# A change to a kernel

A Trainium2 kernel in raw Bass. Each change is traced through the code before it is run; then its result is given, and at the end why.

## The inputs

From the reference program:

~~~python
kernel_name = 'mk_recurrent_d1_jaxref_r8_bffde0'
_drawn_inputs = setup_inputs
def setup_inputs(seed: int=0):
    np.random.seed(seed)
    _w = jnp.asarray
    def _L0_attn_setup():
        import jax, jax.numpy as jnp
        import numpy as np
        from jax.scipy.special import logsumexp
        B, L, E = (2, 128, 128)
        H, D = (8, 64)
        N_ITERS = 20
        key = jax.random.key(seed)
        ks = jax.random.split(key, 5)
        s_in = 1.0 / np.sqrt(E)
        s_out = 1.0 / np.sqrt(H * D)
        return {'x': jax.random.normal(ks[0], (B, L, E), jnp.float32), 'Wq': jax.random.normal(ks[1], (E, H * D), jnp.float32) * s_in, 'bq': jnp.zeros((H * D,), jnp.float32), 'Wk': jax.random.normal(ks[2], (E, H * D), jnp.float32) * s_in, 'bk': jnp.zeros((H * D,), jnp.float32), 'Wv': jax.random.normal(ks[3], (E, H * D), jnp.float32) * s_in, 'bv': jnp.zeros((H * D,), jnp.float32), 'Wo': jax.random.normal(ks[4], (H * D, E), jnp.float32) * s_out, 'bo': jnp.zeros((E,), jnp.float32)}
    _L0_attn_in = _L0_attn_setup()
    def _L0_ffn_setup():
        import jax, jax.numpy as jnp
        import numpy as np
        B, N, D = (4, 256, 128)
        SPARSITY = 0.01
        key = jax.random.key(seed)
        k1, k2, k3 = jax.random.split(key, 3)
        x = jax.random.normal(k1, (B, N, D), dtype=jnp.float32)
        spatial = jax.random.normal(k2, (D, D), dtype=jnp.float32) * 0.02
        freq = jnp.fft.fft(spatial, axis=-1)
        k = int(D * SPARSITY)
        mag = jnp.abs(freq)
        kth = jax.lax.top_k(mag, k)[0][:, -1:]
        w_sparse = jnp.where(mag >= kth, freq, 0.0 + 0j)
        bias = jax.random.normal(k3, (D,), dtype=jnp.float32) * 0.01
        return {'x': x, 'w_freq_real': jnp.real(w_sparse).astype(jnp.float32), 'w_freq_imag': jnp.imag(w_sparse).astype(jnp.float32), 'bias': bias}
    _L0_ffn_in = _L0_ffn_setup()
    _d = {'L0_attn_x': _L0_attn_in['x'], 'L0_attn_Wq': _L0_attn_in['Wq'], 'L0_attn_bq': _L0_attn_in['bq'], 'L0_attn_Wk': _L0_attn_in['Wk'], 'L0_attn_bk': _L0_attn_in['bk'], 'L0_attn_Wv': _L0_attn_in['Wv'], 'L0_attn_bv': _L0_attn_in['bv'], 'L0_attn_Wo': _L0_attn_in['Wo'], 'L0_attn_bo': _L0_attn_in['bo'], 'L0_ffn_w_freq_real': _L0_ffn_in['w_freq_real'], 'L0_ffn_w_freq_imag': _L0_ffn_in['w_freq_imag'], 'L0_ffn_bias': _L0_ffn_in['bias']}
    _x0 = _d['L0_attn_x']
    _d['L0_attn_x'] = jax.random.normal(jax.random.fold_in(jax.random.key(seed), 1), (2, 1024, 128), dtype=_x0.dtype)
    del _x0
    return _d
def setup_inputs(seed=0):
    import zlib
    import numpy as np
    out = dict(_drawn_inputs(seed))
    spreads = {'L0_attn_bq': (0.0, 0.8),
     'L0_attn_bk': (0.0, 0.8),
     'L0_attn_bv': (0.0, 0.342),
     'L0_attn_bo': (0.0, 0.351)}
    factors = {'L0_ffn_bias': 8.0}
    for name, (base, spread) in spreads.items():
        noise = np.random.default_rng([zlib.crc32(name.encode()), seed]).standard_normal(out[name].shape)
        drawn = base * np.exp(spread * noise) if base else spread * noise
        out[name] = jnp.asarray(drawn.astype(out[name].dtype))
    for name, factor in factors.items():
        out[name] = (out[name] * factor).astype(out[name].dtype)
    return out
~~~

## The kernel

This version passes the check below.

~~~python
from contextlib import ExitStack
import math
import concourse.bass as bass
from concourse import mybir
F32 = mybir.dt.float32
F16 = mybir.dt.float16
BF16 = mybir.dt.bfloat16
ACT = mybir.ActivationFunctionType
ALU = mybir.AluOpType
AX = mybir.AxisListType
P = 128
B, L, E = 2, 1024, 128
H, D = 8, 64
NT = L // P
NM = B * H
ITERS = 20
HALF = ITERS // 2
EPS = 1e-5
SCALE = 1.0 / math.sqrt(D)
SHIFT = 14 * math.log(2.0)
G = 4
GW = P // G
HALF_L = L // 2
A_ROW = D
def high_halves(ap):
    return ap.bitcast(BF16)[:, 1::2]
def gated_sinkhorn_attention(nc, a, q_hi, q_lo, k_hi, k_lo, v_dram, o_dram, g_dram, out):
    with ExitStack() as ctx:
        def sb(name, shape, dt=F32):
            return ctx.enter_context(nc.sbuf_tensor(name, shape, dt))
        def sem(name):
            return ctx.enter_context(nc.semaphore(name))
        k_jp = [sb(f"k_jp{s}", [P, NT, 2, L], F16) for s in range(3)]
        k_ip = [sb(f"k_ip{s}", [P, 2, NT, L], F16) for s in range(3)]
        q_main, q_ext = sb("q_main", [P, L], F16), sb("q_ext", [P, L], F16)
        k_main, k_ext = sb("k_main", [P, L], F16), sb("k_ext", [P, L], F16)
        vals = sb("vals", [P, NT * D])
        vals_bf = sb("vals_bf", [P, 3, NT * D], BF16)
        blocks = sb("blocks", [P, 2 * NT * GW])
        vec = {(s, side): sb(f"vec_{side}{s}", [P, NT * 3]) for s in range(3) for side in "uv"}
        ident = sb("ident", [P, P], F16)
        neg_max = sb("neg_max", [P, NT], F16)
        ps_mv = {r: ctx.enter_context(nc.psum_tensor(f"ps_{r}", [P, 512], F32)) for r in "XY"}
        ps_log = [ctx.enter_context(nc.psum_tensor(f"ps_log{i}", [P, 2, 512], F32)) for i in range(2)]
        ps_row = ctx.enter_context(nc.psum_tensor("ps_row", [P, 2, 512], F32))
        init, ident_zero = sem("init"), sem("ident_zero")
        qk_in, v_in, o_out = sem("qk_in"), sem("v_in"), sem("o_out")
        mv_done = {r: sem(f"mv_done_{r}") for r in "XY"}
        chain = {r: sem(f"chain_{r}") for r in "XY"}
        vec_ready = {r: sem(f"vec_ready_{r}") for r in "XY"}
        log_ready, rows_done = sem("log_ready"), sem("rows_done")
        max_ready, neg_ready, bias_ready = sem("max_ready"), sem("neg_ready"), sem("bias_ready")
        row_ps, row_ready = sem("row_ps"), sem("row_ready")
        turned = sem("turned")
        exp_done, lo_done = sem("exp_done"), sem("lo_done")
        v0_exp, v0_step, v0_ready = sem("v0_exp"), sem("v0_step"), sem("v0_ready")
        w_step, w_copied, w_ready = sem("w_step"), sem("w_copied"), sem("w_ready")
        av_mm, av_sum = sem("av_mm"), sem("av_sum")
        o_ready = sem("o_ready")
        x_in, c_in, w_in = [sem(f"x_in{b}") for b in range(B)], sem("c_in"), sem("w_in")
        qk_w_in = sem("qk_w_in")
        const_ready, ln_step, var_ready, std_ready = sem("const_ready"), sem("ln_step"), sem("var_ready"), sem("std_ready")
        w_mm, w_hi, w_out = sem("w_mm"), sem("w_hi"), sem("w_out")
        stored_first, stored, stored_v = sem("stored_first"), sem("stored"), [sem(f"stored_v{b}") for b in range(B)]
        v_mm, v_out, v_sum = sem("v_mm"), sem("v_out"), sem("v_sum")
        sig_done, g_done = sem("sig_done"), sem("g_done")
        e_in, e_ident = sem("e_in"), sem("e_ident")
        e_turned, e_copied = sem("e_turned"), sem("e_copied")
        e_mm, e_read = sem("e_mm"), sem("e_read")
        e_step, e_out, e_written = sem("e_step"), sem("e_out"), sem("e_written")
        block = ctx.enter_context(nc.Block())
        def o_stage(s):
            return k_ip[s][:, 0, 0, :].bitcast(F32)
        def k_stage(s, buf):
            width = P // 2
            at = (NT - 2 + buf) * width
            return k_ip[s][:, :, :, :].rearrange("p h t n -> p (h t) n").bitcast(F32)[:, :, at:at + width]
        def flat(k, dt=F32):
            names = "p t h n -> p (t h n)"
            return k[:, :, :, :].rearrange(names).bitcast(dt) if dt != F16 else k[:, :, :, :].rearrange(names)
        T = B * NT
        taken = [0]
        def piece(n):
            taken[0] += n
            return flat(k_ip[2])[:, taken[0] - n:taken[0]]
        i_x = flat(k_jp[0])[:, 0:T * E].rearrange("p (t e) -> p t e", e=E)
        i_sq = flat(k_jp[0])[:, T * E:2 * T * E].rearrange("p (t e) -> p t e", e=E)
        i_hl = {n: flat(k, F16).rearrange("p (h c t) -> p h c t", h=2, c=H // 2) for n, k in (("q", k_jp[1]), ("k", k_ip[1]))}
        i_v = flat(k_jp[2]).rearrange("p (t n) -> p t n", t=T)
        i_xT = piece(B * L)
        i_w = {"v": piece(H * D)}
        i_b = {"q": piece(H // 2), "k": piece(H // 2), "v": piece(H * D), "gate": piece(E)}
        i_y = piece(T * E).rearrange("p (t e) -> p t e", e=E)
        mean, var, rstd = piece(T), piece(T), piece(T)
        eps = piece(1)
        i_sig = flat(k_ip[2])[:, taken[0]:taken[0] + T * E].rearrange("p (t e) -> p t e", e=E)
        i_w["q"], i_w["k"] = piece(H * D), piece(H * D)
        w_re, w_im, d_cos, d_sin, neg_sin, a_re, a_im, gate_map, i_id = (piece(P) for _ in range(9))
        BANKS = 4
        def qk(pair, b):
            return [("qk", n, pair, 2 * b + c) for n in "qk" for c in range(2)]
        FIRST = [("turn", 0), ("turn", 1)] + qk(0, 0)
        MIDDLE = qk(1, 0) + qk(2, 0)
        LATER = [("turn", 2), ("turn", 3)] + qk(3, 0) + \
                [("fourier", 0), ("fourier", 1), ("fourier", 2)] + [i for pair in range(H // 2) for i in qk(pair, 1)] + \
                [("gate", c) for c in range(T // 4)]
        ITEMS = FIRST + MIDDLE + LATER
        def items_after(n):
            first = len(FIRST) + len(MIDDLE) + n + max(n - NT, 0)
            return range(first, first + (1 if n < NT else 2) if n < 2 * NT else len(ITEMS))
        def item_bank(i):
            return (ps_mv["X"][:, :], ps_row[:, 0, :], ps_mv["Y"][:, :], ps_row[:, 1, :])[i % BANKS]
        N_STORED = 16 * (2 * (B * H - 2) + 1)
        e_o = k_jp[1][:, :, :, :].rearrange("p t h n -> p (t h n)").bitcast(F32).rearrange("p (t n) -> p t n", t=B * NT)
        spare = k_ip[1][:, :, :, :].rearrange("p h t n -> p (h t n)").bitcast(F32)
        e_x, e_g, e_y = (spare[:, i * B * L:(i + 1) * B * L].rearrange("p (t e) -> p t e", e=E) for i in range(3))
        spare = spare[:, 3 * B * L:]
        e_wo, e_bo = spare[:, 0:H // 2 * E].rearrange("p (c e) -> p c e", e=E), spare[:, H // 2 * E:H // 2 * E + E]
        e_oT = spare[:, H // 2 * E + E:H // 2 * E + E + 2 * 512].rearrange("p (b n) -> p b n", b=2)
        e_id = spare[:, H // 2 * E + E + 2 * 512:H // 2 * E + E + 2 * 512 + P]
        UNITS = [[(t, c) for c in range(4)] for t in range(NT)] + [[(t, c) for c in range(3)] for t in range(NT, 2 * NT)] + \
                [[(t + i, 3) for i in range(4)] for t in (NT, NT + 4)]
        GROUP = [u // 4 for u in range(2 * NT)] + [4, 5]
        EARLY = 2 * NT
        def o_view(R):
            if isinstance(R, int) and R - 2 >= STORED:
                h = R - 2 - H
                return e_o[:, NT:2 * NT, h * D:(h + 1) * D]
            return None
        def vec3(s, side):
            return vec[s, side][:, :].rearrange("p (t c) -> p t c", c=3)
        def maxima(s, t):
            return vec3(slot(s + 1), "u")[:, t, 1]
        def vec_bf(s, side):
            return vec[s, side][:, :].bitcast(BF16).rearrange("p (t c two) -> p t c two", c=3, two=2)[:, :, :, 1]
        def slot(m_mod):
            return m_mod % 3
        def count(role, R, it, half):
            first = 2 * HALF * (R - 1) if role == "X" else 2 * HALF * R
            return first + 2 * it + half
        def role_slot(role, s):
            return slot(s + 2) if role == "X" else slot(s)
        def wait(eng, semaphore, value):
            if not isinstance(value, int) or value > 0:
                eng.wait_ge(semaphore, value)
        def rounds(eng, one_round):
            one_round(0, 0, False, True, True, False)
            one_round(1, 1, True, True, True, False)
            with eng.Fori(0, 4) as t:
                for c in range(3):
                    one_round(t * 3 + (2 + c), (2 + c) % 3, True, True, True, True)
            one_round(14, 14 % 3, True, True, True, True)
            one_round(15, 0, True, True, False, True)
            one_round(16, 1, True, False, False, True)
            one_round(17, 2, False, False, False, True)
        @block.tensor
        def _(pe):
            def product(role, R, s, it, half):
                n = count(role, R, it, half)
                ms = role_slot(role, s)
                wait(pe, vec_ready[role], n)
                if isinstance(it, int) and it == 0 and half == 0:
                    if role == "X":
                        pe.wait_ge(vec_ready["Y"], 2 * HALF * R)
                    else:
                        pe.wait_ge(v0_ready, NT * (R + 1))
                        pe.wait_ge(exp_done, 2 * NT * (R + 1))
                        pe.wait_ge(lo_done, NT * (R + 1) - 1)
                if isinstance(it, int) and it == 0 and half == 1 and role == "Y":
                    pe.wait_ge(turned, 16 * NT * (R + 1))
                w = vec_bf(ms, "v" if half == 0 else "u")
                for pair in range(NT // 2):
                    for h in range(2):
                        if isinstance(it, int) and (role, it, half, pair, h) == ("Y", 0, 0, NT // 2 - 1, 1):
                            pe.wait_ge(lo_done, NT * (R + 1))
                        for odd in range(2):
                            t = 2 * pair + odd
                            k = k_jp[ms][:, t, h, :] if half == 0 else k_ip[ms][:, h, t, :]
                            for run in range(2):
                                moving = k.rearrange("p (b c r q) -> p r c b q", c=2, r=2, q=GW)[:, run]
                                if odd:
                                    moving = moving[:, ::-1]
                                g = GW * (2 * odd + run)
                                last = nc.tensor.matmul(ps_mv[role][g:g + 3, :], w[:, t, :], moving,
                                                        start=(pair == 0 and h == 0), stop=(pair == NT // 2 - 1 and h == 1))
                last.then_inc(mv_done[role], 1)
            def row_logits(m, t):
                pe.wait_ge(qk_in, 112 * (m + 1))
                wait(pe, exp_done, 2 * NT * m)
                wait(pe, rows_done, NT * m + t)
                for f in range(2):
                    for buf, q in ((0, q_main[0:D, bass.ts(t, P)]), (1, q_ext[D:P, bass.ts(t + 1, P)])):
                        ins = nc.tensor.matmul(ps_log[buf][:, f, :], q, k_main[buf * D:(buf + 1) * D, f * HALF_L:(f + 1) * HALF_L],
                                               start=True, stop=True)
                        if f == 1:
                            ins.then_inc(log_ready, 1)
            def column_logits(m, t, buf):
                pe.wait_ge(row_ready, m + 1)
                if isinstance(m, int) and m == 1:
                    pe.wait_ge(v_out, 2)
                if not isinstance(t, int) or t >= 2:
                    pe.wait_ge(exp_done, 2 * (NT * m + t - 1))
                for f in range(2):
                    cols = slice(f * HALF_L, (f + 1) * HALF_L)
                    nc.tensor.matmul(ps_log[buf][:, f, :], k_main[:, bass.ts(t, P)], q_main[:, cols], start=True, stop=False)
                    last = nc.tensor.matmul(ps_log[buf][:, f, :], k_ext[0:A_ROW + 1, bass.ts(t, P)], q_ext[0:A_ROW + 1, cols],
                                            start=False, stop=True)
                last.then_inc(log_ready, 1)
            def shifts_as_row(m):
                pe.wait_ge(neg_ready, m + 1)
                for t in range(NT):
                    last = nc.tensor.matmul(ps_row[A_ROW:A_ROW + 1, t // 4, (t % 4) * P:(t % 4 + 1) * P], neg_max[:, t:t + 1],
                                            ident[:, :], start=True, stop=True)
                last.then_inc(row_ps, 1)
            def values(R, s, c):
                if c == 0:
                    pe.wait_ge(w_ready, R - 1)
                if c >= 2:
                    pe.wait_ge(av_sum, 4 * (R - 2) + c - 1)
                k = k_jp[slot(s + 1)]
                for i in range(2):
                    for t in range(NT):
                        for h in range(2):
                            last = nc.tensor.matmul(ps_row[:, c % 2, i * 3 * D:(i + 1) * 3 * D],
                                                    k[:, t, h, (2 * c + i) * P:(2 * c + i + 1) * P],
                                                    vals_bf[:, :, t * D:(t + 1) * D],
                                                    start=(t == 0 and h == 0), stop=(t == NT - 1 and h == 1))
                last.then_inc(av_mm, 1)
            def turn_heads(u):
                if u == 0:
                    pe.wait_ge(e_in, 16 * (STORED + 4))
                    pe.wait_ge(e_ident, 2)
                if u == EARLY:
                    pe.wait_ge(o_ready, NM)
                if u >= 2:
                    pe.wait_ge(e_copied, u - 1)
                for i, (t, c) in enumerate(UNITS[u]):
                    last = nc.tensor.transpose(ps_log[0][:, u % 2, i * P:(i + 1) * P], e_o[:, t, c * P:(c + 1) * P], e_id)
                last.then_inc(e_turned, 1)
            def heads_times_wo(u):
                c_out = GROUP[u]
                pe.wait_ge(e_copied, u + 1)
                if c_out >= 2:
                    pe.wait_ge(e_read, c_out - 1)
                for i, (t, c) in enumerate(UNITS[u]):
                    alone = u >= EARLY
                    last = nc.tensor.matmul(ps_log[1][:, c_out % 2, (t % 4) * P:(t % 4 + 1) * P], e_oT[:, u % 2, i * P:(i + 1) * P],
                                            e_wo[:, c, :], start=(alone or i == 0), stop=(alone or i == len(UNITS[u]) - 1))
                last.then_inc(e_mm, 1)
            def input_item(i):
                bank, item = item_bank(i), ITEMS[i]
                before = {"turn": -1, "gate": ITEMS.index(("fourier", 2)), "qk": ITEMS.index(("turn", item[-1])) if item[0] == "qk" else -1,
                          "fourier": i - 1 if item[1] == 2 else -1}[item[0]]
                if max(before, i - BANKS) >= 0:
                    pe.wait_ge(w_out, max(before, i - BANKS) + 1)
                if item[0] == "turn":
                    pe.wait_ge(ln_step, LN_STEPS * (item[1] + 1))
                    for j in range(4):
                        last = nc.tensor.transpose(bank[:, j * P:(j + 1) * P], i_x[:, 4 * item[1] + j, :], i_id)
                elif item[0] == "qk":
                    _, n, pair, c = item
                    last = nc.tensor.matmul(bank[:, :], i_w[n][:, pair * P:(pair + 1) * P], i_xT[:, c * 512:(c + 1) * 512], start=True, stop=True)
                elif item[0] == "fourier":
                    first, second = ((w_re, d_cos), (w_im, d_sin)), ((w_im, d_cos), (w_re, neg_sin))
                    (l0, r0), (l1, r1) = (first, second, ((a_re, d_cos), (a_im, neg_sin)))[item[1]]
                    nc.tensor.matmul(bank[:, 0:P], l0, r0, start=True, stop=False)
                    last = nc.tensor.matmul(bank[:, 0:P], l1, r1, start=False, stop=True)
                elif item[0] == "gate":
                    for j in range(4):
                        t = 4 * item[1] + j
                        last = nc.tensor.matmul(bank[:, j * P:(j + 1) * P], i_xT[:, t * P:(t + 1) * P], gate_map, start=True, stop=True)
                last.then_inc(w_mm, 1)
            def project_values(t, bank):
                pe.wait_ge(v_out, t + 1)
                nc.tensor.matmul(ps_row[:, bank, :], i_xT[:, bass.ts(t, P)], i_w["v"], start=True, stop=True).then_inc(v_mm, 1)
            pe.wait_ge(const_ready, 3)
            for i in range(len(FIRST)):
                if i == 2:
                    pe.wait_ge(qk_w_in, 16 * 4)
                input_item(i)
            for i in range(len(FIRST), len(FIRST) + len(MIDDLE)):
                input_item(i)
            pe.wait_ge(c_in, 64)
            pe.wait_ge(const_ready, 4)
            pe.wait_ge(w_in, 16 * 3)
            pe.wait_ge(init, INIT)
            for t in range(NT):
                if t % 2 == 0:
                    row_logits(0, t)
                for i in items_after(t):
                    input_item(i)
            shifts_as_row(0)
            for t in range(NT):
                column_logits(0, t, t % 2)
                for i in items_after(NT + t):
                    input_item(i)
            for i in items_after(2 * NT):
                input_item(i)
            pe.wait_ge(w_out, len(ITEMS))
            def one_round(R, s, has_x, has_y, builds, finishes):
                m = R + 1
                def step(it, after=lambda slot_no: None):
                    for half in range(2):
                        if has_y:
                            product("Y", R, s, it, half)
                        after(2 * half)
                        if has_x:
                            product("X", R, s, it, half)
                        after(2 * half + 1)
                rows_at = ROWS_AT if has_x else ROWS_AT_ALONE
                def between(it, n):
                    at = 4 * it + n
                    if finishes and at in VALUES_AT:
                        values(R, s, VALUES_AT.index(at))
                    if builds and at in rows_at:
                        row_logits(m, 2 * rows_at.index(at))
                    if builds and at == SHIFT_AT:
                        shifts_as_row(m)
                for it in range(BUILD_IT):
                    step(it, lambda n: between(it, n))
                if builds:
                    if isinstance(R, int) and R == 0:
                        for t in range(NT):
                            step(BUILD_IT + t, lambda n: project_values(2 * t + n // 2, n // 2) if n % 2 else
                                 column_logits(m, t, t % 2) if n == 0 else None)
                        return
                    with pe.Fori(0, NT // 2) as i:
                        for j in range(2):
                            step(i * 2 + (BUILD_IT + j), lambda n: column_logits(m, i * 2 + j, j) if n == 0 else None)
                elif has_y:
                    with pe.Fori(BUILD_IT, HALF) as it:
                        step(it)
                elif has_x:
                    def output_unit(it, n):
                        if n % 2 == 0:
                            u = 2 * (it - BUILD_IT) + n // 2
                            turn_heads(u)
                            if u:
                                heads_times_wo(u - 1)
                    for it in range(BUILD_IT, HALF):
                        step(it, lambda n: output_unit(it, n))
                    heads_times_wo(EARLY - 1)
            rounds(pe, one_round)
            for u in (EARLY, EARLY + 1):
                turn_heads(u)
            for u in (EARLY, EARLY + 1):
                heads_times_wo(u)
        @block.vector
        def _(dve):
            nc.vector.memset(k_ext[A_ROW:A_ROW + 1, :], 1.0).then_inc(init, 1)
            def factor(role, R, s, it, half):
                n = count(role, R, it, half)
                side = "u" if half == 0 else "v"
                ms = role_slot(role, s)
                v, bf = vec3(ms, side), vec_bf(ms, side)
                tiles = blocks[:, :].rearrange("p (c b r) -> p c b r", c=2, b=NT)
                low, high = slice(0, P // 2), slice(P // 2, P)
                done = CHAIN * n
                dve.wait_ge(mv_done[role], n + 1)
                nc.vector.transpose(blocks[:, :].rearrange("p (b r) -> p b r", r=GW), ps_mv[role][:, :].rearrange("p (b q) -> p b q", q=GW))\
                    .then_inc(chain[role], 1)
                dve.wait_ge(chain[role], done + 1)
                nc.vector.tensor_copy(tiles[low, 0, :, 3:6], tiles[high, 1, :, 0:3]).then_inc(chain[role], 1)
                nc.vector.tensor_copy(tiles[high, 0, :, 3:6], tiles[low, 1, :, 0:3]).then_inc(chain[role], 1)
                dve.wait_ge(chain[role], done + 3)
                nc.vector.reduce_sum(v[:, :, 1], tiles[:, 0, :, 0:6], axis=AX.X).then_inc(chain[role], 1)
                dve.wait_ge(chain[role], done + 4)
                nc.vector.reciprocal(v[:, :, 0], v[:, :, 1]).then_inc(chain[role], 1)
                dve.wait_ge(chain[role], done + 5)
                nc.vector.tensor_tensor(v[:, :, 1], v[:, :, 0], bf[:, :, 0], ALU.subtract).then_inc(chain[role], 1)
                dve.wait_ge(chain[role], done + 6)
                nc.vector.tensor_tensor(v[:, :, 2], v[:, :, 1], bf[:, :, 1], ALU.subtract).then_inc(vec_ready[role], 1)
            def row_max(m, s, t, buf):
                dve.wait_ge(log_ready, 2 * NT * m + t + 1)
                nc.vector.reduce_max(maxima(s, bass.ds(t, 1)), ps_log[buf][:, :, :], axis=AX.XY).then_inc(rows_done, 1)
            def negate_rows(m, s):
                dve.wait_ge(rows_done, NT * m + NT)
                nc.vector.tensor_scalar(neg_max[:, :], maxima(s, slice(None)), -1.0, None, ALU.mult).then_inc(neg_ready, 1)
            def column_max(m, s, t, buf):
                dve.wait_ge(log_ready, 2 * NT * m + NT + t + 1)
                nc.vector.reduce_max(maxima(s, bass.ts(t, 1)), ps_log[buf][:, :, :], axis=AX.XY).then_inc(max_ready, 1)
            def sum_values(R, s, c):
                o = o_stage(slot(s + 1)).rearrange("p (t d) -> p t d", d=D)
                dve.wait_ge(av_mm, 4 * (R - 2) + c + 1)
                nc.vector.reduce_sum(o[:, 2 * c:2 * c + 2, :],
                                     ps_row[:, c % 2, 0:6 * D].rearrange("p (i c d) -> p i d c", i=2, c=3),
                                     axis=AX.X).then_inc(av_sum, 1)
            e_steps = [0]
            def output_group(c):
                tiles = slice(4 * (c if c < 4 else c - 2), 4 * (c if c < 4 else c - 2) + 4)
                y = e_y[:, tiles, :]
                dve.wait_ge(e_mm, 4 * (c + 1) if c < 4 else EARLY + c - 3)
                more = e_bo.unsqueeze(1).broadcast_to([P, 4, E]) if c < 4 else y
                nc.vector.tensor_tensor(y, ps_log[1][:, c % 2, :].rearrange("p (t e) -> p t e", t=4), more, ALU.add).then_inc(e_read, 1)
                if c in (2, 3):
                    return
                dve.wait_ge(e_read, c + 1)
                e_steps[0] += 1
                nc.vector.tensor_tensor(y, y, e_g[:, tiles, :], ALU.mult).then_inc(e_step, 1)
                dve.wait_ge(e_step, e_steps[0])
                nc.vector.tensor_tensor(y, y, e_x[:, tiles, :], ALU.add).then_inc(e_out, 1)
            def one_round(R, s, has_x, has_y, builds, finishes):
                m = R + 1
                def step(it, after=lambda slot_no: None):
                    for half in range(2):
                        if has_y:
                            factor("Y", R, s, it, half)
                        after(2 * half)
                        if has_x:
                            factor("X", R, s, it, half)
                        after(2 * half + 1)
                rows_at = ROWS_AT if has_x else ROWS_AT_ALONE
                def between(it, n):
                    at = 4 * it + n
                    if finishes and at in VALUES_AT:
                        sum_values(R, s, VALUES_AT.index(at))
                    if builds and at in rows_at:
                        for t in (0, 1):
                            row_max(m, s, 2 * rows_at.index(at) + t, t)
                        if at == rows_at[-1]:
                            negate_rows(m, s)
                    if finishes and at == SHIFT_AT - 1:
                        dve.wait_ge(o_ready, R - 1)
                for it in range(BUILD_IT):
                    step(it, lambda n: between(it, n))
                if builds:
                    with dve.Fori(0, NT // 2) as i:
                        for j in range(2):
                            step(i * 2 + (BUILD_IT + j), lambda n: column_max(m, s, i * 2 + j, j) if n == 0 else None)
                elif has_y:
                    with dve.Fori(BUILD_IT, HALF) as it:
                        step(it)
                elif has_x:
                    for it in range(BUILD_IT, HALF):
                        step(it, lambda n: output_group((it - BUILD_IT) // 2 - 1) if n == 0 and it > BUILD_IT and it % 2 == 0 else None)
                    output_group(3)
            def normalise(g):
                part = slice(g * 4, g * 4 + 4)
                x = i_x[:, part, :]
                first = LN_STEPS * g
                dve.wait_ge(x_in[g // 2], 16)
                nc.vector.reduce_sum(mean[:, part], x, axis=AX.X).then_inc(ln_step, 1)
                yield
                dve.wait_ge(ln_step, first + 1)
                nc.vector.tensor_scalar(mean[:, part], mean[:, part], 1.0 / E, None, ALU.mult).then_inc(ln_step, 1)
                dve.wait_ge(ln_step, first + 2)
                nc.vector.tensor_tensor(x, x, mean[:, part].unsqueeze(2).broadcast_to([P, 4, E]), ALU.subtract).then_inc(ln_step, 1)
                yield
                dve.wait_ge(ln_step, first + 3)
                nc.vector.tensor_tensor(i_sq[:, part, :], x, x, ALU.mult).then_inc(ln_step, 1)
                yield
                dve.wait_ge(ln_step, first + 4)
                nc.vector.reduce_sum(var[:, part], i_sq[:, part, :], axis=AX.X).then_inc(var_ready, 1)
                yield
                dve.wait_ge(std_ready, g + 1)
                nc.vector.reciprocal(rstd[:, part], var[:, part]).then_inc(ln_step, 1)
                dve.wait_ge(ln_step, first + 5)
                nc.vector.tensor_tensor(x, x, rstd[:, part].unsqueeze(2).broadcast_to([P, 4, E]), ALU.mult).then_inc(ln_step, 1)
                yield
            def input_item(i):
                bank, item = item_bank(i), ITEMS[i]
                dve.wait_ge(w_mm, i + 1)
                if item[0] == "turn":
                    ins = nc.vector.tensor_copy(i_xT[:, item[1] * 512:(item[1] + 1) * 512], bank[:, :])
                elif item[0] == "qk":
                    _, n, pair, c = item
                    part = i_hl[n][:, :, pair, c * 512:(c + 1) * 512]
                    dve.wait_ge(w_hi, sum(it[0] == "qk" for it in ITEMS[:i + 1]))
                    ins = nc.vector.scalar_tensor_tensor(part[:, 1], bank[:, :], i_b[n][:, pair:pair + 1], part[:, 0], ALU.add, ALU.subtract)
                elif item[0] == "fourier":
                    ins = nc.vector.tensor_scalar((a_re, a_im, gate_map)[item[1]], bank[:, 0:P], (1.0, 1.0, 1.0 / E)[item[1]], None, ALU.mult)
                else:
                    ins = nc.vector.tensor_tensor(i_y[:, 4 * item[1]:4 * item[1] + 4, :], bank[:, :].rearrange("p (t e) -> p t e", t=4),
                                                  i_b["gate"].unsqueeze(1).broadcast_to([P, 4, E]), ALU.add)
                ins.then_inc(w_out, 1)
            for g in range(2):
                for _ in normalise(g):
                    pass
            dve.wait_ge(qk_w_in, 16 * 4)
            for i in range(len(FIRST)):
                input_item(i)
            second = (step for g in (2, 3) for step in normalise(g))
            for i in range(len(FIRST), len(FIRST) + len(MIDDLE)):
                input_item(i)
                for _ in range(2):
                    next(second, None)
            dve.wait_ge(w_in, 16 * 3)
            for t in range(NT):
                row_max(0, 2, t, t % 2)
                for i in items_after(t):
                    input_item(i)
            negate_rows(0, 2)
            for t in range(NT):
                column_max(0, 2, t, t % 2)
                for i in items_after(NT + t):
                    input_item(i)
            for i in items_after(2 * NT):
                input_item(i)
            rounds(dve, one_round)
            output_group(4)
            output_group(5)
        @block.scalar
        def _(act):
            def exponentials(m, s, t, buf):
                k = k_jp[slot(s + 1)]
                logits = ps_log[buf][:, :, :].rearrange("p f n -> p (f n)")
                bias = maxima(s, bass.ds(t, 1))
                act.wait_ge(max_ready, NT * m + t + 1)
                nc.scalar.activation(bias, bias, ACT.Copy, scale=-SCALE, bias=SHIFT).then_inc(bias_ready, 1)
                act.wait_ge(bias_ready, NT * m + t + 1)
                nc.scalar.activation(vec3(slot(s + 1), "v")[:, bass.ds(t, 1), 0], bias, ACT.Exp, scale=-1.0).then_inc(v0_exp, 1)
                wait(act, lo_done, NT * m + t - 1)
                nc.scalar.activation(k[:, bass.ds(t, 1), 0, :], logits.unsqueeze(1), ACT.Exp, bias=bias, scale=SCALE).then_inc(exp_done, 1)
                nc.scalar.activation(k_stage(slot(s + 1), buf), logits.rearrange("p (b n) -> p b n", b=2 * NT), ACT.Exp, bias=bias,
                                     scale=SCALE).then_inc(exp_done, 1)
            def row_to_operand(m):
                act.wait_ge(row_ps, m + 1)
                if isinstance(m, int) and m == 1:
                    nc.scalar.activation(q_ext[A_ROW:A_ROW + 1, 0:HALF_L], ps_row[A_ROW:A_ROW + 1, 0, :], ACT.Copy).then_inc(row_ready, 1)
                    nc.scalar.activation(q_ext[A_ROW:A_ROW + 1, HALF_L:L], ps_row[A_ROW:A_ROW + 1, 1, :], ACT.Copy).then_inc(v_out, 2)
                    return
                nc.scalar.activation(q_ext[A_ROW:A_ROW + 1, :], ps_row[A_ROW:A_ROW + 1, :, :].rearrange("p f n -> p (f n)"), ACT.Copy)\
                    .then_inc(row_ready, 1)
            def copy_unit(u):
                act.wait_ge(e_turned, u + 1)
                if u >= 2:
                    act.wait_ge(e_mm, u - 1)
                width = len(UNITS[u]) * P
                nc.scalar.activation(e_oT[:, u % 2, 0:width], ps_log[0][:, u % 2, 0:width], ACT.Copy).then_inc(e_copied, 1)
            def input_item(i):
                if ITEMS[i][0] == "qk":
                    _, n, pair, c = ITEMS[i]
                    act.wait_ge(w_mm, i + 1)
                    nc.scalar.activation(i_hl[n][:, 0, pair, c * 512:(c + 1) * 512], item_bank(i)[:, :], ACT.Identity,
                                         bias=i_b[n][:, pair:pair + 1]).then_inc(w_hi, 1)
            act.wait_ge(const_ready, 1)
            def deviation(g):
                part = slice(g * 4, g * 4 + 4)
                act.wait_ge(var_ready, g + 1)
                nc.scalar.activation(var[:, part], var[:, part], ACT.Sqrt, bias=eps, scale=1.0 / E).then_inc(std_ready, 1)
            deviation(0)
            deviation(1)
            act.wait_ge(qk_w_in, 16 * 4)
            for i in range(len(FIRST)):
                input_item(i)
            for i in range(len(FIRST), len(FIRST) + len(MIDDLE)):
                input_item(i)
                if i - len(FIRST) in (2, 4):
                    deviation((i - len(FIRST)) // 2 + 1)
            for t in range(NT):
                for i in items_after(t):
                    input_item(i)
            row_to_operand(0)
            for t in range(NT):
                for i in items_after(NT + t):
                    input_item(i)
                exponentials(0, 2, t, t % 2)
            for i in items_after(2 * NT):
                input_item(i)
            act.wait_ge(w_out, len(ITEMS))
            nc.scalar.activation(i_sig, i_y, ACT.Sigmoid).then_inc(sig_done, 1)
            def one_round(R, s, has_x, has_y, builds, finishes):
                m = R + 1
                if finishes:
                    for c in range(2):
                        act.wait_ge(w_step, 2 * (R - 2) + c + 1)
                        nc.scalar.activation(vals_bf[:, c, :], vals[:, :], ACT.Copy).then_inc(w_copied, 1)
                if not builds:
                    if has_x and not has_y:
                        for u in range(EARLY):
                            copy_unit(u)
                    return
                row_to_operand(m)
                if isinstance(R, int) and R == 0:
                    act.wait_ge(stored, N_STORED)
                wait(act, av_mm, 4 * (m - 2) if not isinstance(m, int) or m >= 3 else 0)
                wait(act, o_out, 16 * (m - 2) if not isinstance(m, int) or m >= 3 else 0)
                if isinstance(R, int) and R == 1:
                    for b in range(B):
                        act.wait_ge(stored_v[b], 16 * NT)
                with act.Fori(0, NT // 2) as i:
                    for j in range(2):
                        exponentials(m, s, i * 2 + j, j)
                        if isinstance(R, int) and R == 0:
                            for bank in range(2):
                                t = i * 4 + (2 * j + bank)
                                act.wait_ge(v_mm, t + 1)
                                nc.scalar.activation(i_v[:, bass.ds(t, 1), :], ps_row[:, bank, :].unsqueeze(1), ACT.Copy).then_inc(v_out, 1)
            rounds(act, one_round)
            copy_unit(EARLY)
            copy_unit(EARLY + 1)
        @block.gpsimd
        def _(pool):
            nc.gpsimd.memset(eps, EPS).then_inc(const_ready, 1)
            nc.gpsimd.memset(i_id, 0.0).then_inc(const_ready, 1)
            pool.wait_ge(const_ready, 2)
            nc.gpsimd.affine_select(out=i_id, in_=i_id, compare_op=ALU.not_equal, fill=1.0,
                                    base=0, pattern=[[-1, P]], channel_multiplier=1).then_inc(const_ready, 1)
            pool.wait_ge(c_in, 64)
            nc.gpsimd.tensor_scalar(neg_sin, d_sin, -1.0, None, ALU.mult).then_inc(const_ready, 1)
            nc.gpsimd.memset(ident[:, :], 0.0).then_inc(ident_zero, 1)
            pool.wait_ge(ident_zero, 1)
            nc.gpsimd.affine_select(out=ident[:, :], in_=ident[:, :], compare_op=ALU.not_equal, fill=1.0,
                                    base=0, pattern=[[-1, P]], channel_multiplier=1).then_inc(init, 1)
            def values_and_output(R, ms):
                pool.wait_ge(vec_ready["X"], 2 * HALF * (R - 1))
                pool.wait_ge(v_in, 16 * (R - 1))
                v = vec3(ms, "v")[:, :, 0].unsqueeze(2).broadcast_to([P, NT, D])
                first = vals[:, :].rearrange("p (t d) -> p t d", d=D)
                nc.gpsimd.tensor_tensor(first, first, v, ALU.mult).then_inc(w_step, 1)
                pool.wait_ge(w_copied, 2 * (R - 2) + 1)
                nc.gpsimd.tensor_tensor(vals[:, :], vals[:, :], vals_bf[:, 0, :], ALU.subtract).then_inc(w_step, 1)
                pool.wait_ge(w_copied, 2 * (R - 2) + 2)
                nc.gpsimd.tensor_tensor(vals_bf[:, 2, :], vals[:, :], vals_bf[:, 1, :], ALU.subtract).then_inc(w_ready, 1)
                o = o_stage(ms).rearrange("p (t d) -> p t d", d=D)
                u = vec3(ms, "u")[:, :, 0].unsqueeze(2).broadcast_to([P, NT, D])
                pool.wait_ge(av_sum, 4 * (R - 1))
                kept = o_view(R)
                nc.gpsimd.tensor_tensor(o if kept is None else kept, o, u, ALU.mult).then_inc(o_ready, 1)
            def one_round(R, s, has_x, has_y, builds, finishes):
                if isinstance(R, int) and R == NM:
                    pool.wait_ge(av_mm, 4 * STORED)
                    pool.wait_ge(o_out, 16 * STORED)
                    nc.gpsimd.memset(e_id, 0.0).then_inc(e_ident, 1)
                    pool.wait_ge(e_ident, 1)
                    nc.gpsimd.affine_select(out=e_id, in_=e_id, compare_op=ALU.not_equal, fill=1.0,
                                            base=0, pattern=[[-1, P]], channel_multiplier=1).then_inc(e_ident, 1)
                if finishes:
                    values_and_output(R, slot(s + 1))
                if builds:
                    k = k_jp[slot(s + 1)]
                    with pool.Fori(0, NT // 2) as i:
                        for j in range(2):
                            t = i * 2 + j
                            v, bf = (x[:, bass.ds(t, 1), :] for x in (vec3(slot(s + 1), "v"), vec_bf(slot(s + 1), "v")))
                            pool.wait_ge(v0_exp, NT * (R + 1) + t + 1)
                            nc.gpsimd.tensor_tensor(v[:, :, 1], v[:, :, 0], bf[:, :, 0], ALU.subtract).then_inc(v0_step, 1)
                            pool.wait_ge(v0_step, NT * (R + 1) + t + 1)
                            nc.gpsimd.tensor_tensor(v[:, :, 2], v[:, :, 1], bf[:, :, 1], ALU.subtract).then_inc(v0_ready, 1)
                            pool.wait_ge(exp_done, 2 * NT * (R + 1) + 2 * t + 2)
                            pieces = "p o (b n) -> p (o b) n"
                            nc.gpsimd.tensor_tensor(k[:, bass.ds(t, 1), 1, :].rearrange(pieces, b=2 * NT), k_stage(slot(s + 1), j),
                                                    k[:, bass.ds(t, 1), 0, :].rearrange(pieces, b=2 * NT), ALU.subtract).then_inc(lo_done, 1)
                            if isinstance(R, int) and R == 0:
                                for bank in range(2):
                                    v = i_v[:, bass.ds(i * 4 + (2 * j + bank), 1), :]
                                    pool.wait_ge(v_out, i * 4 + (2 * j + bank + 3))
                                    nc.gpsimd.tensor_tensor(v, v, i_b["v"].unsqueeze(1), ALU.add).then_inc(v_sum, 1)
            one_round(-1, 2, False, False, True, False)
            pool.wait_ge(sig_done, 1)
            nc.gpsimd.tensor_tensor(i_y, i_y, i_sig, ALU.mult).then_inc(g_done, 1)
            rounds(pool, one_round)
        @block.sync
        def _(sp):
            def load_qk(m):
                if m == 0:
                    sp.wait_ge(stored_first, 16 * 4)
                for dst, src in ((q_main[0:D, :], q_hi), (q_main[D:P, :], q_lo), (q_ext[0:D, :], q_hi), (q_ext[D:P, :], q_hi),
                                 (k_main[0:D, :], k_hi), (k_main[D:P, :], k_hi), (k_ext[0:D, :], k_lo)):
                    sp.dma_start(dst, src[m]).then_inc(qk_in, 16)
            def turn_tile(m, ms, t):
                sp.wait_ge(lo_done, NT * m + t + 1)
                sp.dma_start_transpose(k_ip[ms][:, :, :, t * P:(t + 1) * P].rearrange("p h t n -> p (h t) n"),
                                       k_jp[ms][:, t, :, :].rearrange("p h n -> p (h n)")).then_inc(turned, 16)
            tokens = a["L0_attn_x"].rearrange("b (t p) e -> b p t e", p=P)
            def load_tokens(b):
                sp.dma_start(i_x[:, b * NT:(b + 1) * NT, :], tokens[b]).then_inc(x_in[b], 16)
            load_tokens(0)
            for n in "qk":
                sp.dma_start(i_w[n], a[f"L0_attn_W{n}"]).then_inc(qk_w_in, 16)
                sp.dma_start(i_b[n], a[f"L0_attn_b{n}"].rearrange("(c p) -> p c", p=P), allow_slow_non_contiguous=True).then_inc(qk_w_in, 16)
            load_tokens(1)
            for dst, src in ((d_cos, "dft_cos"), (d_sin, "dft_sin"), (w_re, "L0_ffn_w_freq_real"), (w_im, "L0_ffn_w_freq_imag")):
                sp.dma_start(dst, a[src]).then_inc(c_in, 16)
            sp.dma_start(i_w["v"], a["L0_attn_Wv"]).then_inc(w_in, 16)
            for dst, src in ((i_b["v"], a["L0_attn_bv"]), (i_b["gate"], a["L0_ffn_bias"])):
                sp.dma_start(dst, src.rearrange("(a n) -> a n", a=1).partition_broadcast(P)).then_inc(w_in, 16)
            n_stored = [0]
            def store_item(i):
                item = ITEMS[i]
                if item[0] == "qk" and item[3] % 2:
                    _, n, pair, c = item
                    b = c // 2
                    m = b * H + 2 * pair
                    sp.wait_ge(w_out, i + 1)
                    for h, dst in enumerate({"q": (q_hi, q_lo), "k": (k_hi, k_lo)}[n]):
                        sp.dma_start(dst[m:m + 2].rearrange("m d t -> (m d) t"), i_hl[n][:, h, pair, b * L:(b + 1) * L])\
                            .then_inc(stored_first if m == 0 else stored, 16)
                        n_stored[0] += m > 0
            for i in range(len(FIRST)):
                store_item(i)
            load_qk(0)
            for i in range(len(FIRST), len(FIRST) + len(MIDDLE)):
                store_item(i)
            for t in range(NT):
                for i in items_after(t):
                    store_item(i)
            for t in range(NT):
                for i in items_after(NT + t):
                    store_item(i)
                if t == NT - 1:
                    sp.wait_ge(log_ready, 2 * NT)
                    load_qk(1)
                turn_tile(0, 0, t)
            for i in items_after(2 * NT):
                store_item(i)
            assert 16 * (n_stored[0] + 1) == N_STORED
            def one_round(R, s, has_x, has_y, builds, finishes):
                m = R + 1
                if builds and R > 0:
                    sp.wait_ge(log_ready, 2 * NT * m)
                    if R == 1:
                        sp.wait_ge(stored, N_STORED)
                    load_qk(m)
                if R == 0:
                    sp.wait_ge(g_done, 1)
                    sp.dma_start(g_dram, i_y).then_inc(stored, 16)
                if finishes:
                    sp.wait_ge(av_mm, 4 * (R - 1))
                if has_x:
                    if R == 1:
                        for b in range(B):
                            sp.wait_ge(stored_v[b], 16 * NT)
                    sp.dma_start(vals[:, :].unsqueeze(1),
                                 v_dram[bass.ds(R - 1, 1)].rearrange("m p t d -> p m (t d)")).then_inc(v_in, 16)
                if finishes and R - 2 < STORED:
                    sp.wait_ge(o_ready, R - 1)
                    o = o_stage(slot(s + 1))
                    sp.dma_start(o_dram[bass.ds(R - 2, 1)].rearrange("m p t d -> p m (t d)"), o.unsqueeze(1)).then_inc(o_out, 16)
                if R == NM - 1:
                    sp.wait_ge(o_out, 16 * STORED)
                    for i in range(STORED):
                        b, h = i // H, i % H
                        sp.dma_start(e_o[:, b * NT:(b + 1) * NT, h * D:(h + 1) * D], o_dram[i]).then_inc(e_in, 16)
                    sp.dma_start(e_wo, a["L0_attn_Wo"].rearrange("(c p) e -> p c e", p=P)).then_inc(e_in, 16)
                    sp.dma_start(e_bo, a["L0_attn_bo"].rearrange("(a n) -> a n", a=1).partition_broadcast(P)).then_inc(e_in, 16)
                    sp.dma_start(e_x, a["L0_attn_x"].rearrange("b (t p) e -> p (b t) e", p=P)).then_inc(e_in, 16)
                    sp.dma_start(e_g, g_dram).then_inc(e_in, 16)
                if builds:
                    if finishes:
                        sp.wait_ge(o_out, 16 * (R - 1))
                    for t in range(NT):
                        turn_tile(m, slot(s + 1), t)
                        if R == 0:
                            for t_v in (2 * t, 2 * t + 1):
                                b = t_v // NT
                                sp.wait_ge(v_sum, t_v + 1)
                                sp.dma_start(v_dram[b * H:(b + 1) * H, :, t_v % NT, :].rearrange("h p d -> p h d"),
                                             i_v[:, t_v, :].rearrange("p (h d) -> p h d", h=H)).then_inc(stored_v[b], 16)
            for R in range(0, NM + 2):
                one_round(R, R % 3, 1 <= R <= NM, 0 <= R < NM, R + 1 < NM, R >= 2)
            out_tiles = out.rearrange("b (t p) e -> p (b t) e", p=P)
            for c in range(4):
                sp.wait_ge(e_out, c + 1)
                sp.dma_start(out_tiles[:, 4 * c:4 * c + 4, :], e_y[:, 4 * c:4 * c + 4, :]).then_inc(e_written, 16)
            sp.wait_ge(e_written, 16 * 4)
CHAIN = 6
LN_STEPS = 6
VALUES_AT = (2, 3, 4, 5)
ROWS_AT = (2, 3, 4, 5)
ROWS_AT_ALONE = (0, 2, 4, 6)
SHIFT_AT = 7
BUILD_IT = HALF - NT
STORED = NM - 2
INIT = 2
def build(nc, a, out):
    def scratch(name, shape, dt):
        return nc.dram_tensor(name, shape, dt, kind="Internal").ap()
    q_hi, q_lo, k_hi, k_lo = (scratch(n, [NM, D, L], F16) for n in ("q_hi", "q_lo", "k_hi", "k_lo"))
    v_dram = scratch("v_scratch", [NM, P, NT, D], F32)
    o_dram = scratch("o_scratch", [STORED, P, NT, D], F32)
    g_dram = scratch("g_scratch", [P, B * NT, E], F32)
    gated_sinkhorn_attention(nc, a, q_hi, q_lo, k_hi, k_lo, v_dram, o_dram, g_dram, out)
_INS = ["L0_attn_x", "L0_attn_Wq", "L0_attn_bq", "L0_attn_Wk", "L0_attn_bk", "L0_attn_Wv", "L0_attn_bv", "L0_attn_Wo", "L0_attn_bo",
        "L0_ffn_w_freq_real", "L0_ffn_w_freq_imag", "L0_ffn_bias"]
def kernel(**inputs):
    import numpy as _np
    import concourse.bacc as _bacc
    from concourse import mybir as _mybir
    from concourse.bass_utils import run_bass_kernel_spmd as _run
    nc = _bacc.Bacc("TRN2", target_bir_lowering=False, num_devices=1)
    arrays = {name: _np.ascontiguousarray(inputs[name]) for name in _INS}
    turn = 2.0 * _np.pi * (_np.outer(_np.arange(E), _np.arange(E)) % E) / E
    arrays["dft_cos"] = _np.cos(turn).astype(_np.float32)
    arrays["dft_sin"] = _np.sin(turn).astype(_np.float32)
    aps = {name: nc.dram_tensor(f"in_{name}", a.shape, _mybir.dt.from_np(a.dtype), kind="ExternalInput").ap() for name, a in arrays.items()}
    out = nc.dram_tensor("out_0", (B, L, E), _mybir.dt.float32, kind="ExternalOutput").ap()
    build(nc, aps, out)
    r = _run(nc, [{f"in_{name}": a for name, a in arrays.items()}], core_ids=[0])
    return r.results[0]["out_0"]
~~~

## The check

Each version is built for the chip and then run in the instruction-level simulator with its race detector on. The run must end, and the outputs must be finite and agree with the reference within bounds. A version can fail by a data race, a semaphore race, a deadlock, NaN or inf, wrong values, a read of memory that it has not written, or a refusal by the build. The simulator fills memory that was never written with NaN and refuses most reads of bytes that still belong to an earlier tile. The race detector takes semaphore waits and drains, with what follows from them, as order. Queue order serves between TensorE's matmuls and transposes, except in the row-tile case below; on another engine it does not order a compute instruction's write after an earlier compute instruction's read, whatever the distance. It also counts as data races, when nothing orders them, two engines on one PSUM bank and 32-partition quadrant, reads included; two matmuls from different row tiles of one tiling mode into one bank and quadrant; and two Pool instructions in which different Q7 cores both read or both write the same 16 partitions, the cores being counted from each operand's start partition. A wait on an engine's compute instruction covers its earlier compute instructions. Most reads of SBUF or PSUM bytes last written under another tensor's name are refused, padding included.

## Change 1, to the kernel above

~~~diff
--- before.py
+++ after.py
@@ -653,11 +653,13 @@
         @block.sync
         def _(sp):
             def load_qk(m):
-                if m == 0:
-                    sp.wait_ge(stored_first, 16 * 4)
-                for dst, src in ((q_main[0:D, :], q_hi), (q_main[D:P, :], q_lo), (q_ext[0:D, :], q_hi), (q_ext[D:P, :], q_hi),
-                                 (k_main[0:D, :], k_hi), (k_main[D:P, :], k_hi), (k_ext[0:D, :], k_lo)):
-                    sp.dma_start(dst, src[m]).then_inc(qk_in, 16)
+                for n, main, ext in (("q", ((q_main, 0, 0), (q_main, D, 1)), ((q_ext, 0, 0), (q_ext, D, 0))),
+                                     ("k", ((k_main, 0, 0), (k_main, D, 0)), ((k_ext, 0, 1),))):
+                    if m == 0:
+                        sp.wait_ge(w_out, ITEMS.index(("qk", n, 0, 1)) + 1)
+                    for dst, row, h in main + ext:
+                        src = i_hl[n][0:D, h, 0, 0:L] if m == 0 else {"q": (q_hi, q_lo), "k": (k_hi, k_lo)}[n][h][m]
+                        sp.dma_start(dst[row:row + D, :], src).then_inc(qk_in, 16)
             def turn_tile(m, ms, t):
                 sp.wait_ge(lo_done, NT * m + t + 1)
                 sp.dma_start_transpose(k_ip[ms][:, :, :, t * P:(t + 1) * P].rearrange("p h t n -> p (h t) n"),
@@ -687,10 +689,8 @@
                         sp.dma_start(dst[m:m + 2].rearrange("m d t -> (m d) t"), i_hl[n][:, h, pair, b * L:(b + 1) * L])\
                             .then_inc(stored_first if m == 0 else stored, 16)
                         n_stored[0] += m > 0
-            for i in range(len(FIRST)):
-                store_item(i)
             load_qk(0)
-            for i in range(len(FIRST), len(FIRST) + len(MIDDLE)):
+            for i in range(len(FIRST) + len(MIDDLE)):
                 store_item(i)
             for t in range(NT):
                 for i in items_after(t):
@@ -700,6 +700,7 @@
                     store_item(i)
                 if t == NT - 1:
                     sp.wait_ge(log_ready, 2 * NT)
+                    sp.wait_ge(stored_first, 16 * 4)
                     load_qk(1)
                 turn_tile(0, 0, t)
             for i in items_after(2 * NT):
@@ -707,11 +708,6 @@
             assert 16 * (n_stored[0] + 1) == N_STORED
             def one_round(R, s, has_x, has_y, builds, finishes):
                 m = R + 1
-                if builds and R > 0:
-                    sp.wait_ge(log_ready, 2 * NT * m)
-                    if R == 1:
-                        sp.wait_ge(stored, N_STORED)
-                    load_qk(m)
                 if R == 0:
                     sp.wait_ge(g_done, 1)
                     sp.dma_start(g_dram, i_y).then_inc(stored, 16)
@@ -740,6 +736,11 @@
                     if finishes:
                         sp.wait_ge(o_out, 16 * (R - 1))
                     for t in range(NT):
+                        if t == NT - 1 and m + 1 < NM:
+                            sp.wait_ge(log_ready, 2 * NT * (m + 1))
+                            if R == 0:
+                                sp.wait_ge(stored, N_STORED)
+                            load_qk(m + 1)
                         turn_tile(m, slot(s + 1), t)
                         if R == 0:
                             for t_v in (2 * t, 2 * t + 1):
~~~

### Trace

1. Hunks in order.
   - Hunk 1, `load_qk`: the seven loads into `q_main`, `q_ext`, `k_main`, `k_ext` are regrouped as q then k. For m == 0 the source becomes SBUF `i_hl[n][0:D, h, 0, 0:L]` instead of DRAM, and the wait becomes `w_out`.
   - Hunk 2, prologue: `load_qk(0)` moves ahead of the FIRST stores; the two store loops merge.
   - Hunk 3, prologue t == NT - 1: a `stored_first` ≥ 64 wait before `load_qk(1)`.
   - Hunk 4, start of the SP round: the `log_ready`/`stored` waits and `load_qk(m)` are removed.
   - Hunk 5, SP build loop: at t == NT - 1, waits on `log_ready` (and `stored` at R == 0), then `load_qk(m + 1)`.

2. Do the regrouped loads keep destinations and counts? For q: `(q_main, 0, 0)`, `(q_main, D, 1)`, `(q_ext, 0, 0)`, `(q_ext, D, 0)` give hi, lo, hi, hi, as before. For k: `(k_main, 0, 0)`, `(k_main, D, 0)`, `(k_ext, 0, 1)` give hi, hi, lo. That makes 4 + 3 = 7 DMAs of 16, or 112, which is the `112 * (m + 1)` in `row_logits`. `dst[row:row + D, :]` is [64, 1024]. `k_ext` is loaded on rows 0–63 only, so row 64 keeps its memset of 1.0. For m > 0, `{...}[n][h][m]` is [D, L] of the same scratch tensor. Count and shapes agree.

3. Is the SBUF source head 0? `i_hl` is `(h c t)` with h=2, c=4, over 16384 F16 elements, so t = 2048 = B*L. Item ("qk", n, 0, c) writes all 128 partitions of pair 0, columns c*512 up. The old store sent `i_hl[n][:, h, 0, 0:L]` to `dst[0:2]` as `(m d) t`, so partitions 0–63 were head 0 and columns 0:1024 were batch 0. The new slice names the same elements. The partition slice is dim 0, later dims stay inside a row, and each partition is one contiguous 2048-byte run. The q_main rows 64–127 come from partitions 0–63, and a DMA carries separate source and destination addresses; the transfer has no cast and no PSUM side. Legal on SP.

4. Are those bytes written before the read? FIRST is turn0, turn1, q c0, q c1, k c0, k c1, at indices 0 to 5. The q wait is `w_out` ≥ 4 and the k wait is `w_out` ≥ 6. `w_out` is incremented by the DVE at the end of every item, in order. The lo half is DVE's own `scalar_tensor_tensor`. The hi half is ACT's, signalled on `w_hi`; DVE does `dve.wait_ge(w_hi, ...)` with 2 before item 3 and 4 before item 5. So `w_out` ≥ 4 implies both q halves of c0 and c1, and ≥ 6 implies k. Writes and reads go through views of one tensor (`k_jp[1]` or `k_ip[1]`), both as F16. Columns L:2L and other pairs, written later, are disjoint. Closed.

5. Can SP's earlier position block? `load_qk(0)` needs only w_out 6, which DVE reaches from loads SP issued earlier (`x_in`, `qk_w_in`) and from constants that GpSimd makes. The four m == 0 stores then wait on w_out 4 and 6, already reached. MIDDLE stores follow in the same order. No PE, ACT or DVE wait in this phase looks at `stored_first`. No cycle.

6. Who later overwrites `i_hl` while these DMAs still read? The first overwrite is build m = 1 in round 0: ACT `exponentials(1, ...)` into `k_jp[1]` and the `k_ip[1]` stage. Question: are the seven loads finished? PE waited `qk_in` ≥ 112 before `row_logits(0, 0)`, then log_ready, then DVE maxima, then `max_ready` to ACT. Finished. Are the four `stored_first` stores finished, now that `load_qk(0)` no longer waits for them? SP waits `stored_first` ≥ 64 before issuing `load_qk(1)`. `row_logits(1, 0)` waits `qk_in` ≥ 224, and `exponentials(1, 0)` waits `max_ready` ≥ 9, which follows column logits of m = 1 on PE. The chain covers them. The other stores are covered by `act.wait_ge(stored, N_STORED)`. GpSimd and the transposes into slot 1 come after those exponentials.

7. Does `load_qk(1)` read written DRAM? Heads 0 and 1 share `dst[0:2]`, stored under `stored_first`: q hi, q lo, k hi, k lo, so 4 * 16 = 64. The new wait is for all of them. `n_stored` still counts 28 for m > 0, and 16 * 29 = 464 = N_STORED. The assertion holds.

8. Moved load, R = 0: m = 1, t = 7. SP waits `log_ready` ≥ 32, `stored` ≥ 464, then `load_qk(2)`. All stores are issued, and the g_dram store, the 29th, was issued at the top of R = 0. So `stored` can reach 464, and heads 2 onward are in DRAM. Middle, R = 7: m = 8, wait ≥ 144, load 9. Last, R = 13: m = 14, wait ≥ 240, load 15. R = 14 has m + 1 = 16, no load. Loads cover 0..15 once each. The `log_ready` value equals the one the removed block used for the same head.

9. Overwrite of live operands? log_ready gains 8 for rows and 8 for columns per head, so 16(m+1) means head m's last `column_logits` matmul is complete. The Trainium skill (TensorE page) states that MATMULs complete in program order, so earlier readers are done as well. ACT's write of q_ext row 64 is before `row_ready` (and `v_out` 2 for m = 1), which PE waited on; ordered too.

10. Can the new wait ahead of `turn_tile(m, ..., 7)` deadlock? In round 0 PE's `column_logits(1, 7)` waits exp_done ≥ 28, which needs ACT tiles 0..5 of m = 1 and Pool's lo_done, plus `v_mm`/`v_out`/`v_sum` traffic. Pool waits `v_out` up to 2t+4 and PE waits `v_out` ≥ t_v+1; none waits on `stored_v` or `turned` of m = 1. SP's v stores 14 and 15 are delayed, but `stored_v` is first waited in round 1, by SP and by ACT. `turned` for head m is wanted only in product Y of round m, half 1, after the column logits. In general rounds SP passed `o_out` and `av_mm` before the loop as earlier. No cycle.

11. Could early `qk_in` increments meet an older wait? Increments for m+1 are issued after log_ready 16(m+1), and PE has passed every wait for 112(m+1) before that. No semaphore race. `turned` increments: tile 7 only moves later, and the next head's tiles still wait on lo_done that PE's product wait precedes.

12. Did the removed round-start waits guard anything else? At the top of round R ≥ 1 SP has already waited log_ready 16R inside round R-1, and at R = 1 also `stored`. The vals load, output stores and transposes therefore have no less order. Transposes all remain on SP, one stream.

13. Forecast. No fault remains. The riskiest new access is the SBUF read of `i_hl` against ACT's round-0 writes; it closes through `qk_in` ≥ 112, and for the stores through `sp.wait_ge(stored_first, 16 * 4)` ahead of `load_qk(1)`. The version is expected to pass.

Verdict before the run: it passes the check (chance of passing: 93 in 100).

### Result

The version failed with a data race.

~~~text
PsumBankConflict: PSUM bank conflict (core 0): PE WRITE(ps_row) and the earlier Activation READ(ps_row) both use PSUM bank 6, partitions 64-95, and nothing orders them: the earlier instruction is Activation instruction #119 and engine PE is only synchronized with Activation instructions through #118.
Prior Instruction I-10093 : ACT Activation out=[dt.float32@k_jp2_set:R[Activation_tmp_10091][[8192, 128], [1, 512]]] in=[dt.float32@ps_row_set:[[1024, 128], [1, 512]], 0, 1, 0] func=ActivationFunctionType.Copy  update:S[v_out]++1
Current Instruction I-1337 :  PE Matmult wait:S[neg_ready]>=3 out=[dt.float32@ps_row_set+65536:[[1024, 1], [1, 128]]] in=[dt.float16@ident_set:[[128, 128], [1, 128]], dt.float16@neg_max_set:[[8, 128], [1, 1]]] start_tensor_calc=True stop_tensor_calc=True tile_size=(128, 32) tile_position=(0, 64) 
~~~

## Trying a fix

PE's `shifts_as_row(2)` (`neg_ready` ≥ 3, round 1) writes `ps_row` while Activation #119, a round-0 value copy updating `v_out`, is unordered before it. `exp_done` ≥ 32 covers exponentials through tile 7, but the copies of `t` = 14 and 15 come after them; `project_values(15)` waits only `v_out` ≥ 16, two copies short. Previously `load_qk(2)` followed SP's `v_sum` ≥ 16, so `qk_in` ≥ 336 carried that order. Hunk 5's `load_qk(m + 1)` at R = 0 precedes the last two `v_sum` waits, which step 12 overlooked. PE needs both copies finished: `v_out` reaches 2 + 16 = 18, or `2 * NT + 2`. Waiting in `shifts_as_row` guards banks 6 and 7 and keeps the early load; moving the load after the loop would undo it.

~~~diff
--- before.py
+++ after.py
@@ -208,4 +208,6 @@
                 last.then_inc(log_ready, 1)
             def shifts_as_row(m):
+                if isinstance(m, int) and m == 2:
+                    pe.wait_ge(v_out, 2 * NT + 2)
                 pe.wait_ge(neg_ready, m + 1)
                 for t in range(NT):
~~~

The wait covers the last ACT read of each `ps_row` bank before the first shift matmul of head 2. The count 18 is the final total of `v_out`, so no later increment can race. Those copies need only `v_mm` 15 and 16, which PE signals in round 0, so no cycle forms. Later rounds order `ps_row` through `neg_ready`, `av_sum` and `row_ready`. The remaining risk is another order formerly carried by the late `qk_in`; `stored_v` and `lo_done` waits appear to cover it. Chance of passing: 90 in 100.

The patched version passed the check.

The pass confirms that both copies now precede the shift matmuls, on banks 6 and 7; the patched version was not run on a chip. The added wait is real order, so it cures the race and keeps every early load. It gives up only PE's freedom to shift head 2 before the final copy. SP could instead wait `v_sum` ≥ 16 before `load_qk(2)`, holding back that one load and tile 7's transpose.

## Why change 1 failed

A DMA's semaphore hands its waiter everything that the issuing engine had waited for. Here Pool's sixteenth sum waited `v_out` ≥ 18, and SP's late load passed that on to PE.

The Trainium skill's PSUM page says TensorE writing while ScalarE reads one bank and quadrant raises `PSUM_COLLISION` with wrong reads, so the hazard is real on a chip. Eight round-1 products precede the write, but none of them waits for the last two copies, so only timing keeps the write and those reads apart.

The trace in hindsight. Step 12 went wrong. It asked whether "the removed round-start waits guard anything else", then examined only SP's own later DMAs. It overlooked that PE waits on `qk_in` and so inherits what SP waited for earlier. Step 10 had the facts in hand, "SP's v stores 14 and 15 are delayed", but used them only for deadlock.

Listing the waits between the new and old positions of `load_qk(2)` shows `v_sum` 15 and 16; following them through Pool's `pool.wait_ge(v_out, ...)` leads to ACT's `ps_row` reads and then to `shifts_as_row`, where the patched version now waits.

Step 12 also misstates a number: inside round R-1, SP waits `log_ready` 16(R + 1), not 16R. Step 13's "No fault remains" falls with step 12. Steps 2, 4 and 7 hold on the m = 0 SBUF loads, the counts and the store waits.

To carry over. When a DMA is issued earlier on its queue, list each wait it now precedes and ask which engines learned of that wait only through this DMA's semaphore. Check every buffer that those engines reuse, PSUM banks included, even where the DMA does not touch it.
